# A change to a kernel

A Trainium2 kernel in raw Bass. Each change is traced through the code before it is run; then its result is given, and at the end why.

## The inputs

From the reference program:

~~~python
kernel_name = 'mk_flamingo_gated_d1_seqx_r2_4315b5'
~~~

The reference program's inputs, by name, type and shape:

~~~text
x: float32 [2, 2048, 512]
ctx_1024: float32 [2, 154, 512]
g_xattn: float32 [1]
g_ffn: float32 [1]
L0_xattn_W_kv: float32 [512, 1024]
L0_xattn_b_kv: float32 [1024]
L0_xattn_W_o: float32 [512, 512]
L0_xattn_b_o: float32 [512]
L0_ffn_router_w: float32 [512, 8]
L0_ffn_router_b: float32 [8]
L0_ffn_w1: float32 [8, 512, 2048]
L0_ffn_b1: float32 [8, 2048]
L0_ffn_w2: float32 [8, 2048, 512]
L0_ffn_b2: float32 [8, 512]
~~~

## The kernel

This version passes the check below. Parts that the changes do not touch are left out, as marked.

~~~python
import concourse.bass as bass
from concourse import mybir
from contextlib import ExitStack
from itertools import islice
F32 = mybir.dt.float32
F32R = mybir.dt.float32r
BF16 = mybir.dt.bfloat16
F16 = mybir.dt.float16
I32 = mybir.dt.int32
U32 = mybir.dt.uint32
U16 = mybir.dt.uint16
ALU = mybir.AluOpType
ACT = mybir.ActivationFunctionType
AX = mybir.AxisListType
P = 128
B, S, D = 2, 2048, 512
# ... lines 17 to 33 left out
TB = 512
TT = TB // P
BLKS = B * S // TB
NT = B * S // P
FC = F // P
BLOCKS = TOPK // TB
# ... lines 40 to 45 left out
PAIRS = FC // 2
STEPS = BLOCKS * PAIRS
LOADS = 2 * PAIRS
BLOCKS7 = 7
TILES = BLOCKS * TT
# ... lines 51 to 54 left out
SHIFTS = (tuple(range(HIGH_BITS - DIGIT, -1, -DIGIT)), tuple(range(KEY_BITS - DIGIT, -1, -DIGIT)))
ROUNDS = len(SHIFTS[0]) + len(SHIFTS[1])
HALVES = 2
SUMS = 4
PARTS = 5
class Order:
    def __init__(self, engine, sem):
        self.engine, self.sem, self.base = engine, sem, 0
    def mark(self, instruction):
        instruction.then_inc(self.sem, 1)
        self.base = self.base + 1
    def settled(self):
        self.engine.wait_ge(self.sem, self.base)
# ... lines 68 to 87 left out
def attention_block(nc, io, keep):
    with ExitStack() as ctx:
# ... lines 90 to 195 left out
        xf = io["x"].rearrange("b s d -> (b s) d")
        outr = io["out"].rearrange("b s d -> (b s) d")
        xn2_d = io["xn2_d"]
# ... lines 199 to 242 left out
        def _(sp):
# ... lines 244 to 253 left out
            sp.dma_start(xin[:, :, :], rows(xf, 0)).then_inc(s_xin, 16)
# ... lines 255 to 260 left out
            def load_rows(g):
                at_least(sp, s_x1st[g % 2], 16 * (g // 2))
                sp.dma_start(xr[:, g % 2, :, :], rows(xf, g)).then_inc(s_xr[g % 2], 16)
            def load(g):
                sp.wait_ge(xn_ready, g * TT)
                sp.dma_start(xin[:, :, :], rows(xf, g)).then_inc(s_xin, 16)
            def stack_keys():
                sp.wait_ge(stacks_ready, 1)
                sp.wait_ge(kc_hi_done, 2)
                for part, z in enumerate((0, 0, 1)):
                    if z == 1:
                        sp.wait_ge(kc_lo_done, DC)
                    for b in range(B):
                        for j in range(HC):
                            heads, at = kc[j * DH:(j + 1) * DH, z, b, :, :], slice(part * DH, (part + 1) * DH)
                            sp.dma_start(by_chunk(ks[:, b, :, :])[at, :, j, :], heads[:, :, 0:P]).then_inc(s_keys, 16)
                            sp.dma_start(by_chunk(kr[:, b, :, :])[at, :, j, 0:KR], heads[:, :, P:KV]).then_inc(s_keys, 16)
            def stack_queries(g):
# ... lines 279 to 281 left out
                for part, queries in enumerate((qh[:, g % 2, :, :], ql[:, :, :], qh[:, g % 2, :, :])):
                    for j in range(HC):
                        sp.dma_start(by_chunk(qs[:, g % 2, :, :])[part * DH:(part + 1) * DH, :, j, :],
                                     queries[j * DH:(j + 1) * DH, :, :]).then_inc(s_qs, 16)
            def stack_maxima(g):
                sp.wait_ge(mt_ready, g + 1)
                for part, rows_of in enumerate((slice(0, H), slice(32, 32 + H))):
                    sp.dma_start(qs[3 * DH + part:3 * DH + part + 1, g % 2, :, :], mt[rows_of, :]).then_inc(s_m, 16)
# ... lines 290 to 292 left out
            def store_normed(g):
                sp.wait_ge(xn2_ready, (g + 1) * TT)
                sp.dma_start(rows(xn2_d, g), xn2[:, :, :]).then_inc(s_xn2st, 16)
            scan_loads = iter(range(2 * SCANS))
            def load_scans(count):
                for n in islice(scan_loads, count):
# ... lines 299 to 334 left out
        def _(pool):
# ... lines 336 to 338 left out
            order.settled()
# ... lines 340 to 343 left out
            order.settled()
            for tile, value in ((kr[0:STACK, :, :, :], 0.0), (ks[3 * DH:STACK, :, :, :], -1.0),
# ... lines 346 to 349 left out
                order.settled()
            for j in range(HC):
                order.mark(pool.memset(vrh[j * DH:j * DH + KR, :, :, j, DH:VW], 1.0))
            order.settled()
            pool.sem_inc(stacks_ready, 1)
            pool.sem_inc(v_pads_ready, 1)
            def inverse_deviation(g, ln, mv_ready, rstd_ready):
                pool.wait_ge(mv_ready, g + 1)
                order.mark(pool.tensor_tensor(ve[:, ln, :], mv[:, ln, :, 1], eps[:, :], ALU.add))
                order.settled()
# ... lines 360 to 364 left out
            def probs_low(g, c, s):
                n = tile_number(g, c, s)
                pool.wait_ge(l_free, n + 1)
                pool.tensor_tensor(pp[:, 1, c % 2, s, :], es[:, n % EXPS, :], pp[:, 0, c % 2, s, :],
                                   ALU.subtract).then_inc(p_lo, 1)
# ... lines 370 to 384 left out
        def _(act):
# ... lines 386 to 400 left out
            def weights(g, c, s):
# ... lines 402 to 428 left out
            def context_values_high(b):
# ... lines 430 to 434 left out
                for j in range(HC):
                    rest_rows = slice(j * DH, j * DH + KR)
# ... lines 437 to 454 left out
            for s in range(NL):
                if s == HC:
                    context_values_out(1, 1)
                weights(0, 0, s)
            for g in range(BLKS + 1):
                for i in range(SLOTS_OF_BLOCK):
                    c, s = divmod(i, NL)
                    if exists(g) and exists(tile_of(g, i)[0]):
                        weights(*tile_of(g, i))
# ... lines 464 to 486 left out
        def _(dve):
# ... lines 488 to 496 left out
            def query_moments(g):
                order.settled()
# ... lines 499 to 501 left out
            def norm_queries(g, t):
                dve.wait_ge(rstd1_ready, g + 1)
                at_least(dve, q_full, (g - 1) * TT + t + 1)
                dve.tensor_scalar(xn[:, t, :], xin[:, t, :], mv[:, 0, t, 0:1], rstd[:, 0, t:t + 1],
                                  ALU.subtract, ALU.mult).then_inc(xn_ready, 1)
            def norm_result(g, t):
# ... lines 508 to 510 left out
                dve.tensor_scalar(xn2[:, t, :], xr[:, g % 2, t, :], mv[:, 1, t, 0:1], rstd[:, 1, t:t + 1],
                                  ALU.subtract, ALU.mult).then_inc(xn2_ready, 1)
            def queries_low(g, t):
                dve.wait_ge(q_hi, g * TT + t + 1)
                at_least(dve, s_qs, g * STACKED)
                dve.tensor_tensor(ql[:, :, t * P:(t + 1) * P],
                                  query_bank(g, t).rearrange("p (c n) -> p c n", c=DC),
                                  qh[:, g % 2, :, t * P:(t + 1) * P], ALU.subtract).then_inc(q_free, 1)
# ... lines 519 to 525 left out
            def stage_maxima(g):
                dve.wait_ge(b_free, (g + 1) * BU)
                order.mark(dve.tensor_copy(mst[:, :, 0:H], mx[:, :, :]))
                order.settled()
                dve.tensor_tensor(mst[:, :, 32:32 + H], mx[:, :, :], mst[:, :, 0:H], ALU.subtract).then_inc(m_ready, 1)
            def values(g, c, u):
                dve.wait_ge(o_full, (g * DC + c) * 2 + u + 1)
                order.mark(dve.reciprocal(rc[:, u, :, :], po_t[:, u, :, :, DH]))
                order.settled()
# ... lines 535 to 538 left out
            def values_low(g, c):
                dve.wait_ge(v_hi, g * DC + c + 1)
                dve.tensor_tensor(vl[:, g % 2, c, :], ptr[:, :], vh[:, g % 2, c, :], ALU.subtract).then_inc(v_free, 1)
# ... lines 542 to 549 left out
            def result_moments():
                order.settled()
# ... lines 552 to 559 left out
            def scale_power(n):
                lanes, at = scale_lanes[n], 0
                first, span = SCALE_AT[n], slice(SCALE_AT[n], SCALE_AT[n] + len(SCALED[n]))
                dve.wait_ge(amax_T, SCALED[n][-1][-1] + 1)
                for k, columns in enumerate(SCALED[n]):
                    order.mark(dve.tensor_reduce(top[:, first + k:first + k + 1], lanes[0:1, at:at + len(columns) * P],
                                                 AX.X, ALU.max))
                    at += len(columns) * P
                order.settled()
                exponent = KEY_TOP if n == 0 else VALUE_TOP
                order.mark(dve.tensor_scalar(top[:, span], top[:, span], TINY, 2.0 ** -exponent, ALU.max, ALU.mult))
                order.settled()
                order.mark(dve.tensor_single_scalar(powers[:, span, 1].bitcast(I32), top[:, span].bitcast(I32), EXPONENT,
                                                    ALU.bitwise_and))
                order.settled()
                dve.reciprocal(powers[:, span, 0], powers[:, span, 1]).then_inc(powers_ready, 1)
            def scale_out(n):
# ... lines 577 to 580 left out
                order.settled()
# ... lines 582 to 587 left out
            def context_values_low(b):
                n = SCALE_AT[1 + b]
                dve.wait_ge(vh_ready, b * (1 + HC) + 1)
                dve.scalar_tensor_tensor(vml[:, b, :, 0:DH], vraw[:, b, 0, :].rearrange("p (h d) -> p h d", d=DH),
                                         scl[:, n, 0:1], vmh[:, b, :, 0:DH], ALU.mult, ALU.subtract)
                dve.wait_ge(vh_ready, (b + 1) * (1 + HC))
                for j in range(HC):
                    rest_rows = slice(j * DH, j * DH + KR)
                    done = dve.scalar_tensor_tensor(
                        vrl[rest_rows, b, :, j, 0:DH],
                        vraw[rest_rows, b, 1, :].rearrange("p (c j d) -> p c j d", j=HC, d=DH)[:, :, j, :],
                        scl[rest_rows, n, 0:1], vrh[rest_rows, b, :, j, 0:DH], ALU.mult, ALU.subtract)
                done.then_inc(v_ready, 1)
            def gate_scale(b):
                order.mark(dve.tensor_tensor(tgs[:, b, 0:1], scl[:, SCALE_AT[1 + b], 1:2], scl[:, 2, 1:2], ALU.mult))
                order.settled()
                order.mark(dve.tensor_tensor(tgs[:, b, 1:2], tgs[:, b, 0:1], tg[:, :], ALU.mult))
            def out_weights_low(k):
                dve.wait_ge(wo_hi_done, 1)
                dve.scalar_tensor_tensor(wol[:, k, :], wo_raw[:, k, :], scl[:, 2, 0:1], woh[:, k, :],
                                         ALU.mult, ALU.subtract).then_inc(wol_ready, 1)
# ... lines 609 to 622 left out
            for j in range(HC):
                hr = slice(j * DH, (j + 1) * DH)
                dve.tensor_copy(kh[hr, :, :, j, :], kc[hr, 0, :, :, :]).then_inc(kh_ready, 1)
            for z in range(2):
                for u in range(2):
                    dve.scalar_tensor_tensor(kc[:, 1, :, 2 * z + u, :], keys_T[z][:, u, :, 0:KV], scl[:, 0, 0:1],
                                             kc[:, 0, :, 2 * z + u, :], ALU.mult, ALU.subtract).then_inc(kc_lo_done, 1)
# ... lines 630 to 658 left out
            for g in range(BLKS + 2):
                for i in range(SLOTS_OF_BLOCK):
                    c, s = divmod(i, NL)
                    maxima_of = iter(maxima_at(g, i))
                    def maxima(count):
                        for block_of, n in islice(maxima_of, count):
# ... lines 665 to 706 left out
                    if g == 0 and i == 12:
                        context_values_low(1)
                        gate_scale(1)
                        order.settled()
        @block.tensor
        def _(pe):
# ... lines 713 to 737 left out
            def scale_T(n):
                pe.wait_ge(amax_ready, SCALED[n][-1][-1] + 1)
                for at, column in enumerate(column for columns in SCALED[n] for column in columns):
# ... lines 741 to 769 left out
            def values_of(g, c, k):
                u, t2 = divmod(k, 2)
                if k == 0:
                    pe.wait_ge(p_lo, tile_number(g, c, HC) + 1)
                if t2 == 0:
                    at_least(pe, o_free, (g * DC + c) * 2 + u - 1)
                tok, base = slice(k * P, (k + 1) * P), t2 * HC * VW
# ... lines 777 to 786 left out
                if t2 == 1:
# ... lines 788 to 843 left out
            def project(g, t, c):
# ... lines 845 to 852 left out
                tok = slice(t * P, (t + 1) * P)
# ... lines 854 to 920 left out
            early = iter(range(EARLY_MAXIMA))
            for s in range(NL):
# ... lines 923 to 927 left out
                for n in islice(early, 4):
# ... lines 929 to 931 left out
            for g in range(BLKS + 2):
                for i in range(SLOTS_OF_BLOCK):
                    c, s = divmod(i, NL)
                    maxima_of = iter(maxima_at(g, i))
                    def maxima(count):
                        for block_of, n in islice(maxima_of, count):
# ... lines 938 to 975 left out
def experts_block(nc, io, keep):
    with ExitStack() as ctx:
# ... lines 978 to 992 left out
        xf = sb("tokens_T", [P, BLOCKS, DC, TB])
# ... lines 994 to 1001 left out
        gath = sb("gathered", [P, TT, D])
        yb = sb("results", [P, TT, D])
# ... lines 1004 to 1012 left out
        before = sb("before", [P, P], BF16)
# ... lines 1014 to 1042 left out
        tmp = yb[:, :, :].rearrange("p t d -> p (t d)").rearrange("p (k e t) -> p k e t", e=E, t=NT)
        tmp2 = gath[:, 0:2, :].rearrange("p s d -> p (s d)").rearrange("p (k e t) -> p k e t", e=E, t=NT)
# ... lines 1045 to 1059 left out
        py = ps("p_results", [P, TT, 512])
        pt = ps("p_tokens_T", [P, 512])
        sums_of_tokens = gath[:, :, :].rearrange("p (m k) n -> p m k n", m=2)
# ... lines 1063 to 1067 left out
        s_first = [sem(f"first_gathered{k}") for k in range(TILES)]
# ... lines 1069 to 1075 left out
        w_parts, w_sums = sem("weight_sums_part"), sem("weight_sums_ready")
        oh_ready, oh_used = sem("onehot_ready"), sem("onehot_used")
        carried_ready, idx_ready = sem("carried_ready"), sem("index_ready")
        tok_full, tok_out = sem("tokens_full"), sem("tokens_out")
        t_sums, x_hi, x_lo = sem("token_sums_ready"), sem("token_blocks_hi_done"), sem("token_blocks_lo_done")
        expert_added = sem("expert_added")
        up_done, first_out, sums_done = sem("up_products_done"), sem("first_product_out"), sem("product_sums_done")
        relu_done, hid_hi, hid_lo, down_done = sem("relu_done"), sem("hidden_hi_done"), sem("hidden_lo_done"), sem("down_done")
        y_full, y_free, y_scaled = sem("results_full"), sem("results_free"), sem("results_scaled")
        wtop_ready, lanes_full, powers_ready, powers_full, scl_ready = (sem(n) for n in (
            "weights_max_ready", "max_lanes_full", "powers_ready2", "powers_full2", "weight_scales_ready"))
        scale_lanes = {0: pa[:, 1], 1: pt}
# ... lines 1088 to 1104 stand in the diff
        TOKENS_HIGH_AT = {7: (0, 1), 8: (2,), 9: (3,), 10: (4,), 11: (5,), 12: (6,)}
        TOKENS_LOW_AT = {8: (0, 1), 9: (2,), 10: (3,), 11: (4,), 12: (5,), 13: (6,)}
        TOKEN_SUMS_AT = {6: (0, 1), 7: (2,), 9: (3,)}
        SCALE_AT = (6, 7, 8)
        SPREAD_AT, FIRST_SPREAD_AT, COMPACT_AT = (11, 13), (0, 1), 14
        def sequence(e):
            return FIRST_SEQUENCE if is_zero(e) else SEQUENCE
        def place_of(e, kind, j):
            return sequence(e).index((kind, j))
        def parts_of(kind):
            return 3 if kind == "up" else 1
        def parts_until(e, place):
            return sum(parts_of(kind) for kind, _ in sequence(e)[:place])
        def weights_used(e, s, last):
            here = [(e, n) for n in (FIRST_USED if is_zero(e) else USED).get(s, ())]
# ... lines 1120 to 1122 left out
        def pair_number(e, j):
            return e * PAIRS + j
# ... lines 1125 to 1127 left out
        def unit_at(e, s, last):
            if s < PAIRS - 1:
# ... lines 1130 to 1132 left out
        def token_block(b):
            source = TOKEN_BLOCKS[b][0]
            if isinstance(source, int):
                return sums_of_tokens[:, source]
            tb, z = source
            return xf[:, tb, 2 * z:2 * z + 2, :]
        def token_bank(e, q):
            return py[:, q % TT] if is_zero(e) else pt[:, :]
        def up_part(n, part):
            blocks = up_raw(n).rearrange("p (z k) (m f) -> p m z k f", z=2, m=2)
            return blocks[:, 0] if part == 0 else blocks[:, 1, 1:2]
# ... lines 1144 to 1147 left out
        def tile_count(e, tb, q):
            return e * TILES + tb * TT + q
        def hidden_halves(j, k):
            chunk, tb = ((0, 0), (1, 1), (0, 1), (1, 0))[k]
            if tb == 0:
                return h0h[:, j % 2, chunk, :], h0l[:, j % 2, chunk, :], 2 * j + chunk
            return h1h[:, 2 * j + chunk, :], h1l[:, 2 * j + chunk, :], 2 * j + chunk
        def past(engine, semaphore, value):
            if not isinstance(value, int) or value > 0:
                engine.wait_ge(semaphore, value)
        @block.sync
        def _(sp):
# ... lines 1160 to 1164 left out
            def load(e, n):
                kind, j = sequence(e)[n]
                waits(sp, (s_small, 32), (w_lo, e * LOADS + n + 1))
                if kind == "up":
# ... lines 1169 to 1178 left out
            def load_b2(e):
                waits(sp, (s_small, 32), (y_free, e * TILES + TT))
# ... lines 1181 to 1198 left out
            for q in range(TILES):
# ... lines 1200 to 1213 left out
        def _(pool):
# ... lines 1215 to 1222 left out
            order.settled()
# ... lines 1224 to 1230 left out
            order.settled()
# ... lines 1232 to 1234 left out
            def gather(e, q):
                waits(pool, (consts_ready, 1), (idx_ready, e + 1), (tok_full, e * TILES + q - TT + 1))
                pool.indirect_dma_start(gath[:, q % TT, :], None, xn2_d[:, :],
                                        bass.IndirectOffsetOnAxis(ap=idx_g[:, q:q + 1], axis=0)).then_inc(s_gath[q % TT], 16)
            def scatter(e, tb):
                for t in range(TT):
                    waits(pool, (consts_ready, 1), (y_scaled, tile_count(e, tb, t) + 1))
                    pool.indirect_dma_start(outr[:, :], bass.IndirectOffsetOnAxis(
                        ap=idx_s[:, tb * TT + t:tb * TT + t + 1], axis=0), yb[:, t, :], None,
# ... lines 1244 to 1248 left out
            def weight_sums(e, j):
                n, number = place_of(e, "up", j), pair_number(e, j)
                blocks = up_raw(n).rearrange("p (z k) (m f) -> p m z k f", z=2, m=2)
                a11, a12, a21, a22 = (blocks[:, m, z] for m in range(2) for z in range(2))
                raw_in(pool, e, n)
                past(pool, w_lo, e * LOADS + (place_of(e, "up", j - 1) + 1 if j > 0 else 0) + (
                    0 if is_zero(e) and j == 0 else RING))
                pool.tensor_tensor(wsum[:, 0], a21, a22, ALU.add).then_inc(w_parts, 1)
                pool.tensor_tensor(wsum[:, 2], a11, a21, ALU.subtract).then_inc(w_parts, 1)
                pool.wait_ge(w_parts, number * 3 + 2)
                pool.tensor_tensor(wsum[:, 1], wsum[:, 0], a11, ALU.subtract).then_inc(w_parts, 1)
                pool.wait_ge(w_parts, number * 3 + 3)
                pool.tensor_tensor(wsum[:, 3], a12, wsum[:, 1], ALU.subtract).then_inc(w_sums, 1)
            def token_sum(e, k):
                b11, b21, b12, b22 = (xf[:, tb, 2 * z:2 * z + 2, :] for tb in range(2) for z in range(2))
                t1, t2 = sums_of_tokens[:, 0], sums_of_tokens[:, 1]
                if k == 0:
                    pool.wait_ge(tok_out, (e + 1) * TILES)
                    done = pool.tensor_tensor(t1, b12, b11, ALU.subtract)
                elif k == 1:
                    pool.wait_ge(t_sums, e * 4 + 1)
                    done = pool.tensor_tensor(t2, b22, t1, ALU.subtract)
                elif k == 2:
                    done = pool.tensor_tensor(b12, b22, b12, ALU.subtract)
                else:
                    pool.wait_ge(t_sums, e * 4 + 2)
                    pool.wait_ge(x_lo, e * BLOCKS7 + 1)
                    done = pool.tensor_tensor(b11, b21, t2, ALU.subtract)
                done.then_inc(t_sums, 1)
            def expert(e, last):
                for s in range(STEPS):
                    unit = unit_at(e, s, last)
                    if s < PAIRS - 2:
                        weight_sums(e, s + 2)
                    if s in (9, 10) and not last:
                        weight_sums(e + 1, s - 9)
                    if not last:
                        for k in TOKEN_SUMS_AT.get(s, ()):
                            token_sum(e + 1, k)
                    gathers = iter(GATHERS_AT.get(s, ()) if not last else ())
                    if unit:
                        for q in gathers:
                            gather(e + 1, q)
                    for q in gathers:
                        gather(e + 1, q)
                    if s == 0 and not is_zero(e):
                        scatter(e - 1, 1)
                    if s == 1 and not is_zero(e):
# ... lines 1297 to 1302 stand in the diff
                order.settled()
                if left is not None:
# ... lines 1305 to 1317 stand in the diff
            expert(E - 1, True)
            scatter(E - 1, 1)
        @block.scalar
        def _(act):
            def weights_high(e, n, part):
                kind, j = sequence(e)[n]
                if part == 0:
                    raw_in(act, e, n)
                    if n == 0:
                        act.wait_ge(scl_ready, e + 1)
                    if kind == "up":
                        past(act, up_done, (pair_number(e, j) - 1) * len(PRODUCTS))
                    elif not is_zero(e):
                        act.wait_ge(down_done, e * STEPS - PAIRS + j + 1)
                if kind == "down":
                    done = act.activation(w2h[:, 2 * j:2 * j + 2, :], raw[:, n % RING, :].rearrange("p (c d) -> p c d", c=2),
                                          ACT.Copy, scale=scl[:, 1, 0:1])
                elif part < 2:
                    rows_of = slice(0, 2) if part == 0 else slice(2, 3)
                    done = act.activation(w1h[:, j % 2, rows_of], up_part(n, part), ACT.Copy, scale=scl[:, 0, 0:1])
                else:
                    act.wait_ge(w_sums, pair_number(e, j) + 1)
                    done = act.activation(w1h[:, j % 2, 3:BLOCKS7], wsum[:, :, :, :], ACT.Copy, scale=scl[:, 0, 0:1])
                done.then_inc(w_hi, 1)
            def product_out(e, j):
                act.wait_ge(up_done, pair_number(e, j) * len(PRODUCTS) + 1)
                act.activation(first[:, :], pa[:, 0], ACT.Copy).then_inc(first_out, 1)
            def relu(e, j, k):
                number, chunk = pair_number(e, j), hidden_halves(j, k)[2]
                waits(act, (tanh_done, 1), (sums_done, number * SUMS_OF_PAIR + (3, 4, 6, 7)[k]))
# ... lines 1348 to 1350 left out
            def tokens_out(e, q):
                act.wait_ge(tok_full, e * TILES + q + 1)
                act.activation(xf[:, q // TT, :, q % TT * P:(q % TT + 1) * P],
                               token_bank(e, q).rearrange("p (c n) -> p c n", c=DC), ACT.Copy,
                               scale=float(1 << TOKEN_TOP)).then_inc(tok_out, 1)
            def tokens_high(e, b):
                if b == 0:
                    past(act, up_done, e * (PAIRS * len(PRODUCTS)))
                summed = TOKEN_BLOCKS[b][1]
                if summed:
                    act.wait_ge(t_sums, e * 4 + summed)
                else:
                    act.wait_ge(tok_out, e * TILES + (TT if b < 2 else TILES))
# ... lines 1364 to 1367 left out
            def scale(e, tb):
                for t in range(TT):
                    act.wait_ge(y_free, tile_count(e, tb, t) + TT + 1)
                    act.activation(yb[:, t, :], yb[:, t, :], ACT.Copy,
                                   scale=gate_s[:, tb * TT + t:tb * TT + t + 1]).then_inc(y_scaled, 1)
            def expert(e, last):
                for s in range(STEPS):
                    unit = unit_at(e, s, last)
                    scans = iter(scans_at(s) if s < len(SCANS_AT) and not last else ())
                    tiles = iter(TILES_AT.get(s, ()) if not last else ())
                    used = weights_used(e, s, last)
                    downs = [(owner, n, 0) for owner, n in used if sequence(owner)[n][0] == "down"]
                    ups = iter([(owner, n, part) for owner, n in used if sequence(owner)[n][0] == "up" for part in range(3)])
                    if unit:
                        product_out(*unit)
                        for owner, n, part in downs:
                            weights_high(owner, n, part)
                        if s == 0 and not is_zero(e):
                            scale(e - 1, 1)
                        for k in range(4):
                            for owner, n, part in islice(ups, 2 if k == 0 else 1):
                                weights_high(owner, n, part)
                            relu(*unit, k)
                            for n in islice(scans, 1):
                                scan_next(e + 1, n)
                            for q in islice(tiles, 1):
                                tokens_out(e + 1, q)
                    else:
                        if s == PAIRS:
                            scale(e, 0)
                        for owner, n, part in [*downs, *ups]:
                            weights_high(owner, n, part)
                    if not last:
                        for b in TOKENS_HIGH_AT.get(s, ()):
                            tokens_high(e + 1, b)
            act.wait_ge(shifted, 1)
            act.activation(ex_te, scores_te, ACT.Exp).then_inc(exp_done, 1)
            act.wait_ge(s_small, 32)
            act.activation(tg[:, :], gate[:, :], ACT.Tanh).then_inc(tanh_done, 1)
            act.wait_ge(b1_full, 1)
            act.activation(b1t[:, :], pt[:, 0:E * FC], ACT.Copy).then_inc(b1_done, 1)
# ... lines 1409 to 1417 stand in the diff
                    tokens_high(0, 0)
# ... lines 1419 to 1424 stand in the diff
            expert(0, False)
            with act.Fori(1, E - 1) as e:
                expert(e, False)
            expert(E - 1, True)
            scale(E - 1, 1)
        @block.vector
        def _(dve):
            order = Order(dve, dve_order)
            def link(instruction):
                order.mark(instruction)
                order.settled()
# ... lines 1436 to 1438 left out
            def weights_low(e, n, part):
                kind, j = sequence(e)[n]
                dve.wait_ge(w_hi, e * (4 * PAIRS) + parts_until(e, n) + part + 1)
                if kind == "down":
                    dve.scalar_tensor_tensor(w2l[:, 2 * j:2 * j + 2, :], raw[:, n % RING, :].rearrange("p (c d) -> p c d", c=2),
                                             scl[:, 1, 0:1], w2h[:, 2 * j:2 * j + 2, :],
                                             ALU.mult, ALU.subtract).then_inc(w_lo, 1)
                elif part < 2:
                    rows_of = slice(0, 2) if part == 0 else slice(2, 3)
                    dve.scalar_tensor_tensor(w1l[:, j % 2, rows_of], up_part(n, part), scl[:, 0, 0:1], w1h[:, j % 2, rows_of],
                                             ALU.mult, ALU.subtract)
                else:
                    dve.scalar_tensor_tensor(w1l[:, j % 2, 3:BLOCKS7], wsum[:, :, :, :], scl[:, 0, 0:1],
                                             w1h[:, j % 2, 3:BLOCKS7], ALU.mult, ALU.subtract).then_inc(w_lo, 1)
# ... lines 1453 to 1486 left out
            dve.tensor_tensor(scores_te, logits[:, :, :], lmax.unsqueeze(2).broadcast_to([P, NT, E]),
                              ALU.subtract).then_inc(shifted, 1)
# ... lines 1489 to 1503 left out
            def search(key, shifts, done, side):
                for n, shift in enumerate(shifts):
                    now, then = taken[(side + n) % 2], taken[(side + n + 1) % 2]
                    link(dve.scalar_tensor_tensor(cand, places_of, float(1 << shift),
                                                  now[:, TRIES, :].unsqueeze(1).broadcast_to([P, TRIES, E]),
                                                  ALU.mult, ALU.add))
                    for h in range(HALVES):
                        part = slice(h * NT // HALVES, (h + 1) * NT // HALVES)
                        dve.tensor_tensor(
                            try_mask[:, :, part, :],
                            key[:, part, :].unsqueeze(1).broadcast_to([P, TRIES, NT // HALVES, E]),
                            cand.unsqueeze(2).broadcast_to([P, TRIES, NT // HALVES, E]),
# ... lines 1516 to 1522 stand in the diff
                                           AX.X, ALU.add))
                    link(dve.tensor_scalar(now[:, 0:TRIES, :], tries, float(TOPK), float(1 << shift), ALU.is_ge, ALU.mult))
                    link(dve.tensor_reduce(then[:, TRIES, :], now.rearrange("p m e -> p e m"), AX.X, ALU.add))
# ... lines 1526 to 1532 stand in the diff
            link(dve.tensor_tensor(beyond, high, per_token(reached), ALU.subtract))
            link(dve.scalar_tensor_tensor(beyond, beyond, float(1 << KEY_BITS), halves_of[:, :, :, 0], ALU.mult, ALU.add))
            order.mark(dve.tensor_scalar(low, beyond, 0.0, float((1 << KEY_BITS) - 1), ALU.max, ALU.min))
            order.mark(dve.tensor_copy(thr[:, :], reached))
            order.settled()
            order.mark(dve.memset(reached, 0.0))
            link(dve.tensor_single_scalar(thr[:, :], thr[:, :], KEY_BITS, ALU.logical_shift_left))
            side = search(low, SHIFTS[1], len(SHIFTS[0]), side)
            link(dve.tensor_copy(whole, taken[side][:, TRIES, :]))
            link(dve.tensor_tensor(thr[:, :], thr[:, :], whole, ALU.bitwise_or))
            thr_f = per_expert(thr[:, :].bitcast(F32))
            dve.tensor_tensor(mask[:, 0], scores, thr_f, ALU.is_gt).then_inc(mask_ready, 1)
            dve.tensor_tensor(mask[:, 1], scores, thr_f, ALU.is_equal).then_inc(mask_ready, 1)
            dve.wait_ge(counted, ROUNDS + 2)
# ... lines 1547 to 1550 left out
            def places(total):
                link(dve.tensor_tensor_scan(flat(incl), flat(seg), flat(total), 0.0, ALU.mult, ALU.add))
                link(dve.tensor_tensor(incl, incl, total, ALU.subtract))
# ... lines 1554 to 1560 left out
            dve.wait_ge(counted, ROUNDS + 3)
            places(totals[:, 0])
            link(dve.scalar_tensor_tensor(place, place, 1.0, mask[:, 0], ALU.add, ALU.mult))
            link(dve.tensor_scalar(posi, place, 1.0, None, ALU.subtract))
# ... lines 1565 to 1569 left out
            def carry(e):
# ... lines 1571 to 1574 left out
                order.settled()
# ... lines 1576 to 1588 left out
            def lists(e):
                order.settled()
                order.mark(dve.tensor_tensor(gtmp[:, :], compact[:, 2, :], compact[:, 3, :], ALU.add))
                order.settled()
                order.mark(dve.tensor_tensor(gate_g[:, :], gtmp[:, :], compact[:, 4, :], ALU.add))
                dve.scalar_tensor_tensor(idx_g[:, :], compact[:, 0, :], float(P), compact[:, 1, :],
                                         ALU.mult, ALU.add).then_inc(idx_ready, 1)
            def hold(e):
                dve.wait_ge(expert_added, e + 1)
                order.mark(dve.tensor_copy(idx_s[:, :], idx_g[:, :]))
                order.mark(dve.tensor_scalar(gate_s[:, :], gate_g[:, :], tg[:, 0:1], None, ALU.mult))
                order.mark(dve.tensor_copy(y_scale[:, :], y_next[:, :]))
                order.settled()
            def product_sum(e, j, k):
                number = pair_number(e, j)
                products, sums, low = number * len(PRODUCTS), number * SUMS_OF_PAIR, number * 4
# ... lines 1605 to 1615 stand in the diff
                    dve.wait_ge(up_done, products + 4)
                    done = dve.tensor_tensor(hid[:, 0, :], pa[:, 0], first[:, :], ALU.add)
                elif k == 3:
                    dve.wait_ge(sums_done, sums + 2)
                    past(dve, hid_lo, low - 2)
                    dve.wait_ge(up_done, products + 5)
                    done = dve.tensor_tensor(hid[:, 1, :], pa[:, 1], three[:, :], ALU.add)
                elif k == 4:
                    done = dve.tensor_tensor(both[:, :], pa[:, 1], both[:, :], ALU.add)
                elif k == 5:
                    past(dve, hid_lo, low - 1)
                    dve.wait_ge(up_done, products + 6)
                    done = dve.tensor_tensor(hid[:, 2, :], pa[:, 2], three[:, :], ALU.add)
                else:
                    dve.wait_ge(sums_done, sums + 5)
                    past(dve, hid_lo, low)
                    dve.wait_ge(up_done, products + 7)
                    done = dve.tensor_tensor(hid[:, 3, :], pa[:, 1], both[:, :], ALU.add)
                done.then_inc(sums_done, 1)
            def hidden_high(e, j, k):
                dve.wait_ge(relu_done, pair_number(e, j) * 4 + k + 1)
                if k == 0:
                    if j > 1:
                        dve.wait_ge(down_done, e * STEPS + j - 1)
                    elif not is_zero(e):
                        dve.wait_ge(down_done, e * STEPS + j + 1 - PAIRS)
                dve.tensor_copy(hidden_halves(j, k)[0], hid[:, k, :]).then_inc(hid_hi, 1)
            def hidden_low(e, j, k):
                high, low, _ = hidden_halves(j, k)
                dve.wait_ge(hid_hi, pair_number(e, j) * 4 + k + 1)
                dve.tensor_tensor(low, hid[:, k, :], high, ALU.subtract).then_inc(hid_lo, 1)
            def tokens_low(e, b):
                dve.wait_ge(x_hi, e * BLOCKS7 + b + 1)
                dve.tensor_tensor(xl[:, b], token_block(b), xh[:, b], ALU.subtract).then_inc(x_lo, 1)
            def biased(e, tb, t):
                if t == 0:
                    dve.wait_ge(s_b2, e * 16 + 16)
                if tb == 1:
                    dve.wait_ge(s_scat[t], e * (16 * BLOCKS) + 16)
                if t < TT - 1:
                    dve.wait_ge(y_full, (e * BLOCKS + tb) * (TT - 1) + t + 1)
                else:
                    dve.wait_ge(down_done, e * STEPS + (tb + 1) * PAIRS)
                dve.scalar_tensor_tensor(yb[:, t, :], py[:, t, :], y_scale[:, 0:1], b2b[:, :],
                                         ALU.mult, ALU.add).then_inc(y_free, 1)
            ORDERED = 1 + 3 + 3 + 10
            dve.wait_ge(parts_ready, 1)
            carry(0)
            one_hot(0, 0)
# ... lines 1665 to 1686 stand in the diff
                others(2)
                middle()
                product_sum(e, j, 2)
                product_sum(e, j, 3)
                product_sum(e, j, 4)
                hidden_high(e, j, 0)
                hidden_low(e, j, 0)
                others(2)
                product_sum(e, j, 5)
# ... lines 1696 to 1703 stand in the diff
                hidden_high(e, j, 3)
                result(3)
                hidden_low(e, j, 3)
            unit_work(0, 0, lambda count: None, lambda: None, lambda t: None)
            def expert(e, last, ahead):
                for s in range(STEPS):
                    unit = unit_at(e, s, last)
                    split = iter([(owner, n, part) for owner, n in weights_used(e, s, last)
                                  for part in range(parts_of(sequence(owner)[n][0]))])
                    def weights_of(count):
                        for owner, n, part in islice(split, count):
                            weights_low(owner, n, part)
# ... lines 1716 to 1734 left out
                    if s == PAIRS:
# ... lines 1736 to 1756 left out
        def _(pe):
# ... lines 1758 to 1761 left out
            def scale_T(e):
                lanes = scale_lanes[0 if is_zero(e) else 1]
                if not is_zero(e):
                    pe.wait_ge(tok_out, (e + 1) * TILES)
# ... lines 1766 to 1774 left out
            for n in range(ROUNDS):
# ... lines 1776 to 1786 left out
            pe.wait_ge(mask_ready, HALVES * ROUNDS + 2)
            pe.matmul(pt[:, :], ones[:, :], flat_mask, start=True, stop=True).then_inc(counted, 1)
            pe.matmul(pa[:, 0, 0:E * NT], before[:, :], flat_mask[:, E * NT:2 * E * NT], start=True, stop=True).then_inc(counted, 1)
            pe.wait_ge(mask_ready, HALVES * ROUNDS + 3)
            pe.matmul(pt[:, 0:E * NT], ones[:, :], flat_mask[:, 0:E * NT], start=True, stop=True)
            pe.matmul(pa[:, 0, 0:E * NT], before[:, :], flat_mask[:, 0:E * NT], start=True, stop=True).then_inc(counted, 1)
            def compaction(e, half):
                pe.wait_ge(oh_ready, e * 2 + half + 1)
                if half == 0:
                    pe.wait_ge(carried_ready, e + 1)
                for t in range(NT // 2):
                    tile = half * (NT // 2) + t
                    done = pe.matmul(pt[:, 0:PARTS * SLOTS], onehot_p[:, t, :],
                                     carried[:, tile, :, :].rearrange("p k j -> p (k j)"),
                                     start=tile == 0, stop=tile == NT - 1)
# ... lines 1802 to 1808 stand in the diff
                    tile = gath[:, q % TT, :]
                    pe.wait_ge(s_gath[q % TT], e * (BLOCKS * 16) + (q // TT + 1 - BLOCKS) * 16)
                    pe.wait_ge(tok_out, e * TILES + q)
                for c in range(DC):
                    done = pe.transpose(token_bank(e, q)[:, c * P:(c + 1) * P], tile[:, c * P:(c + 1) * P], ident[:, :])
                done.then_inc(tok_full, 1)
            def product(e, j, k):
                number = pair_number(e, j)
                weights, tokens, bank = UP_BLOCKS[PRODUCTS[k]]
                if k == 0:
                    pe.wait_ge(w_lo, e * LOADS + place_of(e, "up", j) + 1 + RING)
# ... lines 1820 to 1827 stand in the diff
                    pe.wait_ge(sums_done, number * SUMS_OF_PAIR + (1, 2, 5)[k - 4])
                for z in range(2):
                    begin, end = z == 0, z == 1
                    pe.matmul(pa[:, bank], w1h[:, j % 2, weights, z, :], xh[:, tokens, z, :],
                              start=begin, stop=False)
                    pe.matmul(pa[:, bank], w1h[:, j % 2, weights, z, :], xl[:, tokens, z, :], start=False, stop=False)
                    done = pe.matmul(pa[:, bank], w1l[:, j % 2, weights, z, :], xh[:, tokens, z, :], start=False, stop=end)
                done.then_inc(up_done, 1)
            def group(e, s, g):
                tb, j = divmod(s, PAIRS)
                chunk, t = divmod(g, TT)
                high, low, at = hidden_halves(j, ((0, 3), (2, 1))[tb][chunk])
                if g == 0:
                    pe.wait_ge(w_lo, e * LOADS + place_of(e, "down", j) + 1 + RING)
                if t == 0:
                    pe.wait_ge(hid_lo, pair_number(e, j) * 4 + ((1, 4), (3, 3))[tb][chunk])
                if j == 0 and chunk == 0:
                    pe.wait_ge(y_free, tile_count(e, tb, t) + 1)
                tok, begin, end = slice(t * P, (t + 1) * P), j == 0 and chunk == 0, j == PAIRS - 1 and chunk == 1
# ... lines 1847 to 1853 left out
            def expert(e, last, ahead):
                for s in range(STEPS):
                    unit = unit_at(e, s, last)
                    tiles = iter(TILES_AT.get(s, ()) if not last else ())
                    for item in MIXED:
# ... lines 1859 to 1863 left out
                        if item in ("g1", "g4", "g6"):
                            for q in islice(tiles, 1):
                                transposed(e + 1, q)
                        if s == SCALE_AT[0] and item == "g6" and not last:
                            scale_T(e + 1)
                        if s == SCALE_AT[1] and item == "g6" and not last:
                            scale_all(e + 1)
                        if item == "g7":
# ... lines 1872 to 1875 left out
            for q in range(TILES):
                transposed(0, q)
            for k in range(len(PRODUCTS)):
# ... lines 1879 to 1884 left out
def build(nc, io):
    with ExitStack() as ctx:
# ... lines 1887 to 1892 left out
        io["xn2_d"] = nc.dram_tensor("normed_rows", [B * S, D], F32).ap()
# ... lines 1894 to 1898 left out
def kernel(**inputs):
# ... lines 1900 to 1904 left out
    for short, name in _INS.items():
        a = np.ascontiguousarray(inputs[name])
        arrays[f"in_{short}"] = a
        io[short] = nc.dram_tensor(f"in_{short}", a.shape, mybir.dt.from_np(a.dtype), kind="ExternalInput").ap()
    io["out"] = nc.dram_tensor("out_rows", (B, S, D), F32, kind="ExternalOutput").ap()
# ... lines 1910 to 1912 left out
~~~

## The check

Each version is built for the chip and then run in the instruction-level simulator with its race detector on. The run must end, and the outputs must be finite and agree with the reference within bounds. A version can fail by a data race, a semaphore race, a deadlock, NaN or inf, wrong values, a read of memory that it has not written, or a refusal by the build. The simulator fills memory that was never written with NaN and refuses most reads of bytes that still belong to an earlier tile.

## Change 1, to the kernel above

~~~diff
--- before.py
+++ after.py
@@ -1088,17 +1088,19 @@
         outr = io["out"].rearrange("b s d -> (b s) d")
         xn2_d = io["xn2_d"]
         block = ctx.enter_context(nc.Block())
-        FIRST_SEQUENCE = ([("up", 0), ("up", 1), ("down", 0)] +
+        FIRST_SPLITS = ((0, 0), (0, 1), (0, 2), (1, 0), (2, 0), (2, 1))
+        FIRST_SEQUENCE = ([("up", 0), ("down", 0), ("up", 1)] +
                           [half for j in range(1, PAIRS - 1) for half in (("down", j), ("up", j + 1))] + [("down", PAIRS - 1)])
-        SEQUENCE = [("up", 0), ("up", 1)] + [("down", j) for j in range(PAIRS)] + [("up", j) for j in range(2, PAIRS)]
+        SEQUENCE = ([("up", 0), ("up", 1)] + [("down", j) for j in range(PAIRS - 1)] +
+                    [("up", j) for j in range(2, PAIRS)] + [("down", PAIRS - 1)])
         FIRST_USED = {**{s: (3 + 2 * s, 4 + 2 * s) for s in range(PAIRS - 2)}, PAIRS - 2: (LOADS - 1,)}
-        USED = {**{s: (10 + s,) for s in range(PAIRS - 2)}, 0: (9, 10)}
+        USED = {s: (9 + s,) for s in range(PAIRS - 1)}
         NEXT_USED = {9: (0,), 10: (1,), 11: (2, 3), 12: (4,), 13: (5,), 14: (6,), 15: (7, 8)}
-        PRODUCTS = ("11*11", "S2*T2", "S1*T1", "12*21", "S3*T3", "S4*22", "22*T4")
+        PRODUCTS = ("11*11", "S1*T1", "S2*T2", "12*21", "S3*T3", "S4*22", "22*T4")
         UP_BLOCKS = {"11*11": (0, 0, 0), "S2*T2": (4, 3, 1), "S1*T1": (3, 2, 2), "12*21": (1, 1, 0), "S3*T3": (5, 4, 1),
                      "S4*22": (6, 5, 2), "22*T4": (2, 6, 1)}
         SUMS_OF_PAIR = 7
-        MIXED = (0, 1, 2, "g0", "g1", 3, "g2", 4, "g3", "g4", 5, "g5", 6, "g6", "g7")
+        MIXED = (0, "g0", 1, "g1", 2, "g2", 3, "g3", 4, "g4", 5, "g5", 6, "g6", "g7")
         SCANS_AT = (1, 3, 3, 3, 3, 3)
         TILES_AT = {3: (0, 1, 2), 4: (3, 4, 5), 5: (6, 7)}
         GATHERS_AT = {2: (0, 1, 2, 3), 3: (4, 5, 6), 4: (7,)}
@@ -1297,6 +1299,7 @@
                         scattered(e)
                     if s == 11:
                         scatter(e, 0)
+            weight_sums(0, 0)
             pool.wait_ge(scores_ready, 1)
             for k, (value, left) in enumerate(((scores, rest), (rest, ex), (ex, None))):
                 order.mark(pool.tensor_copy(parts[:, :, :, 2 + k], value))
@@ -1305,13 +1308,12 @@
                     order.mark(pool.tensor_tensor(left, value, parts[:, :, :, 2 + k], ALU.subtract))
                     order.settled()
             pool.sem_inc(parts_ready, 1)
-            weight_sums(0, 0)
-            weight_sums(0, 1)
             pool.wait_ge(idx_ready, 1)
             for q in range(TILES):
-                pool.indirect_dma_start((yb, gath)[q // TT][:, q % TT, :], None, xn2_d[:, :],
+                pool.indirect_dma_start((gath, yb)[q // TT][:, q % TT, :], None, xn2_d[:, :],
                                         bass.IndirectOffsetOnAxis(ap=idx_g[:, q:q + 1], axis=0))\
                     .then_inc(s_first[q], 16)
+            weight_sums(0, 1)
             expert(0, False)
             with pool.Fori(1, E - 1) as e:
                 expert(e, False)
@@ -1409,9 +1411,8 @@
             for k in range(2):
                 act.wait_ge(s_scan[k], 16 * 3)
                 scan_weights(act, keep, 2 * SCANS - 2 + k, scan[:, k, :])
-            for n in range(3):
-                for part in range(parts_of(FIRST_SEQUENCE[n][0])):
-                    weights_high(0, n, part)
+            for n, part in FIRST_SPLITS:
+                weights_high(0, n, part)
             for q in range(TILES):
                 tokens_out(0, q)
                 if q == TT - 1:
@@ -1419,6 +1420,7 @@
                     tokens_high(0, 1)
             for b in range(2, BLOCKS7):
                 tokens_high(0, b)
+            weights_high(0, 2, 2)
             product_out(0, 0)
             for k in range(4):
                 relu(0, 0, k)
@@ -1516,7 +1518,7 @@
                             ALU.is_ge).then_inc(mask_ready, 1)
                     for step in islice(scale_steps, {2: 1, 3: 3, 4: 2, 5: 2, 6: 2}.get(done + n, 0)):
                         scale_step(0, step)
-                    for weights, part in islice(first_low, int(done + n >= ROUNDS - 7)):
+                    for weights, part in islice(first_low, int(done + n >= ROUNDS - 2)):
                         weights_low(0, weights, part)
                     dve.wait_ge(counted, done + n + 1)
                     link(dve.tensor_reduce(tries, pt[:, 0:TRIES * E * SUMS].rearrange("p (m t e) -> p m e t", t=SUMS, e=E),
@@ -1526,7 +1528,7 @@
                 return (side + len(shifts)) % 2
             def per_token(v):
                 return v.unsqueeze(1).broadcast_to([P, NT, E])
-            scale_steps, first_low = iter(range(10)), iter([(n, part) for n in range(3) for part in range(parts_of(FIRST_SEQUENCE[n][0]))])
+            scale_steps, first_low = iter(range(10)), iter(FIRST_SPLITS[:2])
             side = search(high, SHIFTS[0], 0, 0)
             reached = taken[side][:, TRIES, :]
             beyond = place.rearrange("p e t -> p (e t)").rearrange("p (t e) -> p t e", e=E)
@@ -1605,11 +1607,10 @@
                 if k == 0:
                     dve.wait_ge(first_out, number + 1)
                     past(dve, sums_done, sums)
-                    dve.wait_ge(up_done, products + 2)
+                    dve.wait_ge(up_done, products + 3)
                     done = dve.tensor_tensor(both[:, :], pa[:, 1], first[:, :], ALU.add)
                 elif k == 1:
                     dve.wait_ge(sums_done, sums + 1)
-                    dve.wait_ge(up_done, products + 3)
                     done = dve.tensor_tensor(three[:, :], pa[:, 2], both[:, :], ALU.add)
                 elif k == 2:
                     past(dve, hid_lo, low - 3)
@@ -1665,22 +1666,32 @@
             one_hot(0, 1)
             compacted(0)
             lists(0)
+            for weights, part in FIRST_SPLITS[2:]:
+                weights_low(0, weights, part)
             tokens_low(0, 0)
             tokens_low(0, 1)
-            b11, b21, b12, b22 = (xf[:, tb, 2 * z:2 * z + 2, :] for tb in range(2) for z in range(2))
-            t1, t2 = sums_of_tokens[:, 0], sums_of_tokens[:, 1]
-            dve.wait_ge(tok_out, TILES)
-            dve.tensor_tensor(t1, b12, b11, ALU.subtract).then_inc(t_sums, 1)
-            dve.wait_ge(t_sums, 1)
-            dve.tensor_tensor(t2, b22, t1, ALU.subtract).then_inc(t_sums, 1)
+            for q in range(TT):
+                columns = slice(q * P, (q + 1) * P)
+                b11, b21, b12, b22 = (xf[:, tb, 2 * z:2 * z + 2, columns] for tb in range(2) for z in range(2))
+                t1, t2 = (sums_of_tokens[:, k, :, columns] for k in range(2))
+                dve.wait_ge(tok_out, TT + q + 1)
+                order.mark(dve.tensor_tensor(t1, b12, b11, ALU.subtract))
+                order.settled()
+                done = dve.tensor_tensor(t2, b22, t1, ALU.subtract)
+                if q < TT - 1:
+                    order.mark(done)
+            done.then_inc(t_sums, 2)
+            b12, b22 = xf[:, 1, 0:2, :], xf[:, 1, 2:4, :]
+            dve.tensor_tensor(b12, b22, b12, ALU.subtract).then_inc(t_sums, 1)
             tokens_low(0, 2)
-            dve.tensor_tensor(b12, b22, b12, ALU.subtract).then_inc(t_sums, 1)
             tokens_low(0, 3)
+            b11, b21, t2 = xf[:, 0, 0:2, :], xf[:, 0, 2:4, :], sums_of_tokens[:, 1]
             dve.wait_ge(t_sums, 2)
             dve.wait_ge(x_lo, 1)
             dve.tensor_tensor(b11, b21, t2, ALU.subtract).then_inc(t_sums, 1)
             for b in range(4, BLOCKS7):
                 tokens_low(0, b)
+            weights_low(0, 2, 2)
             def unit_work(e, j, others, middle, result):
                 product_sum(e, j, 0)
                 product_sum(e, j, 1)
@@ -1696,8 +1707,8 @@
                 hidden_high(e, j, 1)
                 result(0)
                 hidden_low(e, j, 1)
+                product_sum(e, j, 6)
                 hidden_high(e, j, 2)
-                product_sum(e, j, 6)
                 hidden_low(e, j, 2)
                 result(1)
                 result(2)
@@ -1802,7 +1813,7 @@
                 done.then_inc(oh_used, 1)
             def transposed(e, q):
                 if is_zero(e):
-                    tile = (yb, gath)[q // TT][:, q % TT, :]
+                    tile = (gath, yb)[q // TT][:, q % TT, :]
                     pe.wait_ge(s_first[q], 16)
                     past(pe, tok_out, q - TT + 1)
                 else:
@@ -1820,8 +1831,8 @@
                     past(pe, sums_done, (number - 1) * SUMS_OF_PAIR + 3)
                 if j == 0:
                     pe.wait_ge(x_lo, e * BLOCKS7 + tokens + 1)
-                if k == 1:
-                    past(pe, sums_done, number * SUMS_OF_PAIR)
+                if k in (1, 2):
+                    past(pe, sums_done, number * SUMS_OF_PAIR + k - 2)
                 if k == 3:
                     pe.wait_ge(first_out, number + 1)
                 if k > 3:
~~~

### Trace

1. The hunks, in order.
 - Constants: FIRST_SEQUENCE is now up0, down0, up1, down1, up2, ...; SEQUENCE moves down7 to the end; USED becomes {s: (9+s,)}. PRODUCTS swaps its second and third entries, so the PSUM banks run 0,2,1,0,1,2,1. MIXED alternates products and groups.
 - Pool: `weight_sums(0, 0)` goes before `scores_ready` and `weight_sums(0, 1)` after the first gathers. Tiles 0-3 go to gath and 4-7 to yb.
 - ACT: follows FIRST_SPLITS, with part (2,2) after the token blocks.
 - DVE search: two early splits instead of seven.
 - product_sum: k=0 waits for three products, and k=1 loses its `up_done` wait.
 - DVE startup: the remaining splits, token sums by 128 columns, `then_inc(t_sums, 2)`, T3 earlier, (2,2) last.
 - unit_work: sum 6 goes before hidden_high 2.
 - PE: `transposed` picks (gath, yb); the `product` waits for k=1 and k=2 change.

2. Sequence numbers, with PAIRS=8, LOADS=16, STEPS=16. First expert: index 0 up0, 1 down0, 2 up1, 3 down1, 4 up2, ..., 14 up7, 15 down7. FIRST_USED at s=0 is (3,4) = down1, up2, and at s=6 it is 15. Nothing is missed: 0-2 come from startup. Later experts: 0 up0, 1 up1, 2-8 down0-6, 9-14 up2-7, 15 down7. NEXT_USED covers 0-8 and USED covers 9-15 at s=0..6. Each index appears once, in order.

3. Is down7 ready at step 7? Group g0 waits w_lo ≥ e·16+15+1+RING. DVE splits index 15 at s=6, one step earlier. The ACT write of w2h for down7 waits down_done ≥ e·16-8+8 = e·16, which is the end of the previous expert. Met.

4. `weight_sums` and the single wsum. For e≥1, j=2 waits for place(up1)+1 = 2 items, split in the previous expert. j=3 waits for 10 items (up2, split at s=0), while the pool is at s=1. j=7 waits for 14, split at s=4, pool at s=5. (e+1, 0) at s=9 waits (e+1)·16+RING, complete from s=6. For e=0, j=1 waits 1+RING, which is DVE part (0,2). j=2 waits 3+RING, which is (2,2). No wait looks forward.

5. Can startup close a cycle? Pool computes (0,0), the score parts, then waits idx_ready, gathers, and does (0,1). ACT does (0,0), (0,1), then (0,2) on w_sums 1, then (1,0), (2,0), (2,1), and the token work. DVE runs `lists(0)` (idx_ready) before (0,2), so the gathers do not hang on w_lo. (0,2) then gives w_lo 1+RING, the pool makes w_sums 2, and ACT's (2,2) finds it after `tokens_high(0, 6)`. DVE waits w_hi = 3+1+2+1 = 7 for (2,2), and ACT has seven parts by then. `tokens_high(0, 6)` needs t_sums 4, which DVE gives before it reaches (2,2). It drains.

6. Early splits: `int(done + n >= ROUNDS - 2)` is true in two rounds, and the iterator holds exactly two pairs. None is lost; FIRST_SPLITS[2:] plus (2,2) completes the seven. The increments of w_lo remain items 0, 1, 2 in order.

7. Do the token sums overwrite tiles still unread? sums_of_tokens covers gath slots 0-1 and 2-3. The first trip waits tok_out ≥ 5. ACT issues `tokens_out` in order after tok_full, so PE has read tiles 0-3, which are exactly what gath now holds. Tiles 4-7 sit in yb and are not touched. With the old mapping this would race; the swap in both pool and PE closes it. Column slice q needs tiles q and 4+q, and tok_out ≥ 4+q+1 gives both. q=3 waits for 8.

8. t1 then t2: `order.mark`, `order.settled()` sit between them. The t2 of q=0..2 are marked and settled by the next trip; the last one carries the t_sums update. So t_sums 2 stands for all columns, with shapes [P,2,128] on each side. ACT's wait for 1 or 2 is met only by that update.

9. Is an increment of 2 on a Vector instruction legal? The Trainium skill's overview lists "compute semaphores by 1". It does not say the builder refuses other amounts, and the printed lines do not show another such update on an engine instruction. This stays a residual risk. Total for expert 0: 2+1+1 = 4, matching `e * 4 + ...` later.

10. T3 in place on b12 comes after the q loop: b12's other reader is t1, settled by then, and ACT's block from that place waits for its sum. Which block needs which count is in TOKEN_BLOCKS, not printed. T4 overwrites b11 after x_lo 1, hence after ACT's and DVE's reads of block 0; t_sums 2 covers its read of t2.

11. PSUM banks. k=1 writes bank 2 and waits 7n-1 = 7(n-1)+6, the previous sum 5, its last reader. k=2 writes bank 1 and waits 7n, the previous sum 6. k=0 keeps sum 2 of the previous pair; k=3 waits first_out. k=4 (bank 1) waits sum 0, k=5 (bank 2) sum 1, k=6 (bank 1) sum 4. For n=0 the values -1 and 0 are skipped by `past`. Sum 0 waits products+3, so both bank 1 and bank 2 are full before sums 0 and 1; the removed wait in sum 1 is covered on the same queue.

12. Does the new MIXED deadlock? Groups wait on hid_lo of an earlier unit and on y_free. g0 now precedes products 1 and 2. If DVE gave y_free for g0 at step 0 only inside that step's unit_work, it would block, since sum 0 needs product 2. The old order would block as well, because result(0) stands after sum 5, needing product 5, and old g0 came before product 3. So the results belong to the previous step: at step 15, result(0) needs y_full from g4, result(1) g5, result(2) g6. The exact calls are left out.

13. Transposes at g1, g4, g6: at s=3, g4's tile waits for tokens_out after relu 0, needing sum 2 and product 3, which stands before g4. g6 needs relu 1, sum 3, product 4, also earlier. Open order.

14. Sum 6 moved ahead: it waits hid_lo = 4n (older pair), sum 4 and product 6; PE has only g5 before 6. relu 3 gets its input sooner; hidden_high 2 waits only relu 2, after sum 5. No loop.

15. Later gathers into gath: `gather(1, q)` waits tok_full ≥ 5+q, beyond the first read of slot q at tok_full q+1. biased writes yb after PE groups that follow all transposes. Whether wsum shares bytes with routing scratch is in unseen lines.

16. Weighing: no cycle, race or wrong count was found. The riskiest access is t1/t2 written into gath while tiles 5-7 are still being transposed; `dve.wait_ge(tok_out, TT + q + 1)` with the swapped tile places closes it. What remains is the increment by 2 and the unprinted aliases of wsum. The forecast is a pass.

Verdict before the run: it passes the check (chance of passing: 80 in 100).

### Result

The version passed the check.

## Why change 1 passed

A near version failed with a data race:

~~~text
RaceCondition: Single-core race (core 0)
WRITE(gathered) without proper synchronization with prior op READ(gathered) which is PE instruction #3556, but this WRITE is only synchronized with PE instructions through #3555.
Prior Instruction I-12732 :  PE Matmult wait:S[tokens_out]>=2 out=[dt.float32@p_results_set+512:[[2048, 128], [1, 128]]] in=[dt.float32@identity_set:[[128, 128], [1, 128]], dt.float32@gathered_set+512:[[2048, 128], [1, 128]]] start_tensor_calc=True stop_tensor_calc=True is_transpose=True tile_size=(128, 128) tile_position=(0, 0) 
[cut]
~~~

From that version to this one:

~~~diff
--- before.py
+++ after.py
@@ -1311,5 +1311,5 @@
             pool.wait_ge(idx_ready, 1)
             for q in range(TILES):
-                pool.indirect_dma_start((yb, gath)[q // TT][:, q % TT, :], None, xn2_d[:, :],
+                pool.indirect_dma_start((gath, yb)[q // TT][:, q % TT, :], None, xn2_d[:, :],
                                         bass.IndirectOffsetOnAxis(ap=idx_g[:, q:q + 1], axis=0))\
                     .then_inc(s_first[q], 16)
@@ -1814,5 +1814,5 @@
             def transposed(e, q):
                 if is_zero(e):
-                    tile = (yb, gath)[q // TT][:, q % TT, :]
+                    tile = (gath, yb)[q // TT][:, q % TT, :]
                     pe.wait_ge(s_first[q], 16)
                     past(pe, tok_out, q - TT + 1)
~~~

The easiest place to break is the Vector engine's first column trip. It waits `dve.wait_ge(tok_out, TT + q + 1)`, which is 5 at q=0, then writes `t1`. `sums_of_tokens` is a view of `gath`, so that write touches columns 0 to 127 of slots 0 and 1. A count of 5 proves that tiles 0 to 4 were transposed and copied out, and says nothing about tiles 5 to 7. The kernel is safe because `tile = (gath, yb)[q // TT][:, q % TT, :]`, with the same pair in the gather, puts tiles 0 to 3 in `gath` and the unfinished ones in `yb`.

The near version has `(yb, gath)`. Its message names a read of `gathered_set+512` (slot 1, columns 0 to 127) by a transpose behind `S[tokens_out]>=2`. From `past(pe, tok_out, q - TT + 1)`, 2 means q=5, and `p_results_set+512` is bank 1 = 5 % 4. The WRITE is ordered only through PE #3555, the instruction before #3556. The writer is not printed; it is likely the q=0 `t1` subtraction. The deciding rule, that a write must be ordered after every earlier read of its bytes, comes from the message; the tile placement comes from the code.

On a chip. No chip run of this version is shown, and a pass in the simulator leaves that open.

The trace in hindsight. The forecast was right. Step 7 decided it: tok_out 5 covers all four `gath` tiles, and its "With the old mapping this would race" is what the near version's run reports. Recounted and holding: the w_hi count of 7, sum waits 7n-1 and 7n, t_sums total of 4, and gather wait 5+q. Step 15 is thin: it tests expert 1's gathers only against transposes, not against readers of `t1` and `t2`; `idx_ready` 2 should cover those, though the `lists(1)` call is not printed. Steps 5 and 10 rest on the unprinted TOKEN_BLOCKS, and step 12 on unprinted result calls. The result settles, for the build and simulator only, step 9's doubt on `then_inc(t_sums, 2)` and step 16's on wsum aliases.

To carry over. When a whole-tensor wait is split into per-column waits and the result goes into a buffer that also held the inputs, check at the first trip's count which input tiles are still unread and which buffer holds them.
